# A change to a kernel

A Trainium2 kernel in raw Bass. Each change is traced through the code before it is run; then its result is given, and at the end why.

## The inputs

From the reference program:

~~~python
kernel_name = 'mk_gnn_ffn_d1_gnn_r8_6b59af'
~~~

The reference program's inputs, by name, type and shape:

~~~text
x: float32 [1250, 512]
src: int32 [20000]
dst: int32 [20000]
L0_gnn_Wq: float32 [512, 2048]
L0_gnn_bq: float32 [2048]
L0_gnn_Wk: float32 [512, 2048]
L0_gnn_bk: float32 [2048]
L0_gnn_Wv: float32 [512, 2048]
L0_gnn_bv: float32 [2048]
L0_gnn_Wskip: float32 [512, 2048]
L0_gnn_bskip: float32 [2048]
L0_gnn_Wlin: float32 [2048, 512]
L0_gnn_blin: float32 [512]
L0_gnn_gamma: float32 [512]
L0_gnn_beta: float32 [512]
L0_ffn_and_w1: float32 [160, 160]
L0_ffn_and_b1: float32 [160]
L0_ffn_and_w2: float32 [160, 160]
L0_ffn_and_b2: float32 [160]
L0_ffn_or_w1: float32 [160, 160]
L0_ffn_or_b1: float32 [160]
L0_ffn_or_w2: float32 [160, 160]
L0_ffn_or_b2: float32 [160]
L0_ffn_xor_w1: float32 [160, 160]
L0_ffn_xor_b1: float32 [160]
L0_ffn_xor_w2: float32 [160, 160]
L0_ffn_xor_b2: float32 [160]
~~~

## The kernel

This version passes the check below. Parts that the changes do not touch are left out, as marked.

~~~python
from contextlib import ExitStack
import numpy as np
import concourse.bass as bass
from concourse import mybir
F32 = mybir.dt.float32
F32R = mybir.dt.float32r
BF16 = mybir.dt.bfloat16
F16 = mybir.dt.float16
I32 = mybir.dt.int32
U16 = mybir.dt.uint16
U8 = mybir.dt.uint8
ALU = mybir.AluOpType
ACT = mybir.ActivationFunctionType
AX_X = mybir.AxisListType.X
N = 1250
E = 20000
D = 512
H = 4
P = 128
R = 125
NT = N // R
ET = E // R
KC = D // P
GT = 2
GC = GT * R
NG = NT // GT
RESULTS = 3
RING = 6
MARGIN = 2
SCALE = 1.0 / float(np.sqrt(D))
MASKED = 1.0e30
EPS = 1e-5
BANK = 512
HID = 160
FEAT = 6
ROUND = 12582912.0
LO_HI_OUT = 80
G_PROD, M_PROD, K_PROD = range(3)
LAST_G = 3 * (H - 1)
COLS = [(0, 512), (512, 512), (1024, N - 1024)]
PLANES = 3
NP = -(-N // PLANES)
PT_GROUPS = [(0, 4), (4, 4), (8, 2)]
def window(d):
    share = ET // NT
    return range(max(0, share * d - MARGIN), min(ET, share * (d + 1) + MARGIN))
def part(d, i):
    w = window(d)
    return w[len(w) * i // KC:len(w) * (i + 1) // KC]
def operands(p):
    h, kind = divmod(p, 3)
    return [5 * h + 2 * kind + i for i in range(2 if kind < K_PROD else 1)]
def graph_layer(nc, x, src, dst, weights, bias_cols, blin, gamma, beta, mlp_w1, mlp_w2, mlp_b2, out):
    mats = nc.dram_tensor("products", [2 * H, P, 2, KC, D], F32).ap()
    with ExitStack() as ctx:
        at = [(nc.sbuf_base + 63) // 64 * 64]
        sizes = {F32: 4, F32R: 4, I32: 4, BF16: 2, F16: 2, U16: 2}
        def put(name, shape, dt):
            t = nc.alloc_sbuf_tensor_at(name, shape, dt, offset=at[0])
            at[0] += (int(np.prod(shape[1:])) * sizes[dt] + 31) // 32 * 32
            return t
        def sem(name):
            return ctx.enter_context(nc.semaphore(name))
# ... lines 64 to 87 left out
        nib_id = put("nib_id", [P, 16], F32)
# ... lines 89 to 95 left out
        small = ones
# ... lines 97 to 125 left out
        tT = [put(f"tT{i}", [P, 2, KC, GC], F32R) for i in range(2)]
        pT = [put(f"pT{i}", [P, 2, NT, R], F32R) for i in range(2)]
        y = put("y", [P, 2, NT, D], F32R)
        maskb = put("maskb", [P, N], BF16)
        prob = [put(f"prob{i}", [P, N], F32) for i in range(2)]
        assert at[0] <= nc.sbuf_usable_end, at[0] - nc.sbuf_usable_end
        featT = put("featT", [FEAT, 2, R], F32)
        assert at[0] <= nc.sbuf_usable_end, at[0] - nc.sbuf_usable_end
        at[0] = arena
        gamma_bc = put("gamma_bc", [P, D], F32)
        beta_bc = put("beta_bc", [P, D], F32)
        w2_bc = put("w2_bc", [P, 3 * HID], F32)
        w1_sb = put("w1_sb", [FEAT, 3 * HID], F32)
        b2_bc = put("b2_bc", [P, 3], F32)
        xres = put("xres", [P, D], F32)
        xz = [put(f"xz{i}", [P, D], F32) for i in range(RESULTS)]
        assert at[0] <= arena + 2 * KC * D * 4, at[0] - arena
        ps_s = ctx.enter_context(nc.psum_tensor("ps_s", [P, 3 * BANK], F32))
        ps_t = ctx.enter_context(nc.psum_tensor("ps_t", [P, 2, BANK], F32))
        ps_o = ctx.enter_context(nc.psum_tensor("ps_o", [P, BANK], F32))
        ps_r = ctx.enter_context(nc.psum_tensor("ps_r", [P, 2, BANK], F32))
        wbank = [ps_t[:, 0, :], ps_t[:, 1, :], ps_o[:, :], ps_r[:, 0, :]]
        ps_brow = ps_r[0:4, 1, :]
# ... lines 149 to 154 left out
        x_in, edges_in, bias_in, tail_in = sem("x_in"), sem("edges_in"), sem("bias_in"), sem("tail_in")
# ... lines 156 to 160 left out
        prod_done, prod_hi, prod_free = sem("prod_done"), sem("prod_hi"), sem("prod_free")
        ksplit_ready = sem("ksplit_ready")
        uv_done, uv_saved, uvT_done, g0_ready = sem("uv_done"), sem("uv_saved"), sem("uvT_done"), sem("g0_ready")
        cd_rows_done, cd_rows_saved = sem("cd_rows_done"), sem("cd_rows_saved")
        onehot_ready, onehot_used, packed_ready, count_saved = (sem("onehot_ready"), sem("onehot_used"),
                                                                sem("packed_ready"), sem("count_saved"))
        ln_var, ln_rstd, xn_ready = sem("ln_var"), sem("ln_rstd"), sem("xn_ready")
        xt_done, xt_hi, xt_free = sem("xt_done"), sem("xt_hi"), sem("xt_free")
        dve_step = sem("dve_step")
        pool_step = sem("pool_step")
        bias_parts, u_ready, cd_done, cd_ready, total_done, total_ready = (
            sem("bias_parts"), sem("u_ready"), sem("cd_done"), sem("cd_ready"), sem("total_done"),
            sem("total_ready"))
# ... lines 174 to 185 left out
        tail_step = sem("tail_step")
        h_var, h_rstd, h_norm, h_res = sem("h_var"), sem("h_rstd"), sem("h_norm"), sem("h_res")
        z_var, z_rstd, z_norm = sem("z_var"), sem("z_rstd"), sem("z_norm")
        feat_ready, featT_ready, z_final, o_ready = (sem("feat_ready"), sem("featT_ready"), sem("z_final"),
                                                     sem("o_ready"))
        block = ctx.enter_context(nc.Block())
        def last_use(n):
            h, m = divmod(n, 5)
            return 3 * h + (0, 0, 1, 2, 2)[m]
        fill = {}
# ... lines 196 to 207 left out
        def side_fills(last, k):
            if k % 2 and k < NT - 1:
                return [(fill[last, "t", k] + half, k // 2 + 1, half) for half in range(2)]
            if not last and k in (NT, NT + 1):
                return [(8 + k, 0, k - NT)]
            return []
        def rot(h, local):
            return 2 + 20 * h + local
        @block.sync
        def _(sp):
            sp.dma_start(edge_i[0:R, 0, :], src).then_inc(edges_in, 16)
            sp.dma_start(edge_i[0:R, 1, :], dst).then_inc(edges_in, 16)
            for n in range(5 * H):
                if n >= 2:
                    sp.wait_ge(split_ready[n % 2], n // 2)
                sp.dma_start(stage[n % 2][:], weights[n % 5][n // 5]).then_inc(stage_in[n % 2], 16)
                if n == 1:
                    sp.dma_start(bcol[:], bias_cols).then_inc(bias_in, 16)
                    sp.dma_start(acc[0:R, :, :], x.rearrange("(t p) n -> p t n", p=R)).then_inc(x_in, 16)
                    sp.dma_start(srow_bc[0:R, :], blin.partition_broadcast(R)).then_inc(bias_in, 16)
            sp.wait_ge(prod_done, 12 * H)
            for i in range(KC):
                sp.wait_ge(prod_out[i], 32 * H)
            sp.dma_start(gbuf[:].bitcast(F32), mats[0]).then_inc(g_in, 16)
            sp.dma_start(mbuf[:].bitcast(F32), mats[1]).then_inc(m_in, 16)
            for h in range(H - 1):
                sp.wait_ge(rot_done, rot(h, 10))
                sp.dma_start(mbuf[:].bitcast(F32), mats[2 * h + 3]).then_inc(m_in, 16)
                sp.wait_ge(rot_done, rot(h, 18))
                sp.dma_start(gbuf[:].bitcast(F32), mats[2 * h + 2]).then_inc(g_in, 16)
            sp.wait_ge(rot_done, rot(H - 1, 10))
            sp.dma_start(gamma_bc[0:R, :], gamma.partition_broadcast(R)).then_inc(tail_in, 16)
            sp.dma_start(beta_bc[0:R, :], beta.partition_broadcast(R)).then_inc(tail_in, 16)
            sp.dma_start(w2_bc[0:R, :], mlp_w2.partition_broadcast(R)).then_inc(tail_in, 16)
            sp.dma_start(b2_bc[0:R, :], mlp_b2.partition_broadcast(R)).then_inc(tail_in, 16)
            sp.dma_start(w1_sb[:], mlp_w1).then_inc(tail_in, 16)
            for t in range(NT + 4):
                if t < NT:
                    if t >= 1:
                        sp.wait_ge(h_res, t)
                    sp.dma_start(xres[0:R, :], x[R * t:R * t + R, :]).then_inc(xres_in, 16)
                if t >= 4:
                    done = t - 4
                    sp.wait_ge(o_ready, done + 1)
                    sp.dma_start(out[R * done:R * done + R, :],
                                 xz[done % RESULTS][0:R, :]).then_inc(out_done[done % RESULTS], 16)
            for i in range(RESULTS):
                sp.wait_ge(out_done[i], 16 * len(range(i, NT, RESULTS)))
        @block.gpsimd
        def _(pool):
            nc.gpsimd.iota(node_id[0:R, :], [[1, N]], base=0, channel_multiplier=0,
                           allow_small_or_imprecise_dtypes=True).then_inc(ids_ready, 1)
            nc.gpsimd.memset(ones[:], 1.0).then_inc(pool_step, 1)
            nc.gpsimd.memset(ident[:], 0.0).then_inc(pool_step, 1)
            nc.gpsimd.memset(sel[:], 0.0).then_inc(pool_step, 1)
            nc.gpsimd.memset(eps_pow[:], -0.5).then_inc(pool_step, 1)
            nc.gpsimd.memset(big[:], MASKED).then_inc(pool_step, 1)
            nc.gpsimd.memset(bpad[:].bitcast(F32), 0.0).then_inc(pool_step, 1)
            pool.wait_ge(pool_step, 6)
            nc.gpsimd.affine_select(out=ident[:], in_=ident[:], compare_op=ALU.not_equal, fill=1.0, base=0,
                                    pattern=[[-1, P]], channel_multiplier=1).then_inc(consts_ready, 1)
            nc.gpsimd.iota(bits_w[0:R, :], [[0, 4], [-1, 16]], base=16, channel_multiplier=0,
                           allow_small_or_imprecise_dtypes=True).then_inc(consts_ready, 1)
            nc.gpsimd.iota(nib_id[0:R, :], [[1, 16]], base=int(ROUND), channel_multiplier=0,
                           allow_small_or_imprecise_dtypes=True).then_inc(consts_ready, 1)
            nc.gpsimd.affine_select(out=sel[:, 0, :], in_=sel[:, 0, :], compare_op=ALU.is_ge, fill=1.0,
                                    base=-2, pattern=[[0, R]], channel_multiplier=1).then_inc(consts_ready, 1)
            nc.gpsimd.affine_select(out=sel[:, 1, :], in_=sel[:, 1, :], compare_op=ALU.is_ge, fill=1.0,
                                    base=1, pattern=[[0, R]], channel_multiplier=-1).then_inc(consts_ready, 1)
            def store_product(p, i):
                pool.wait_ge(prod_free, 4 * p + i + 1)
                pool.dma_start(mats[2 * (p // 3) + p % 3, :, :, i],
                               prod_parts[:, :, i, :].bitcast(F32)).then_inc(prod_out[i], 16)
            def split_lo(p):
                for n in operands(p):
                    if n % 2:
                        pool.wait_ge(hi_ready[1], n // 2 + 1)
                        nc.gpsimd.tensor_tensor(opnd[n % 4][1][:], stage[1][:], opnd[n % 4][0][:].bitcast(F32),
                                                ALU.subtract).then_inc(split_ready[1], 1)
            steps = [6]
            def link(ins):
                steps[0] += 1
                ins.then_inc(pool_step, 1)
                pool.wait_ge(pool_step, steps[0])
            def factors(t, ready):
                link(nc.gpsimd.tensor_scalar(veps[0:R, t], mv[0:R, t, 1], EPS, None, ALU.add))
                link(nc.gpsimd.tensor_tensor(rstd[0:R, t], veps[0:R, t], eps_pow[0:R, t], ALU.pow))
                link(nc.gpsimd.tensor_tensor(nmr[0:R, t], mv[0:R, t, 0], rstd[0:R, t], ALU.mult))
                nc.gpsimd.tensor_scalar(nmr[0:R, t], nmr[0:R, t], -1.0, None, ALU.mult).then_inc(ready, 1)
            split_lo(0)
            for p in range(3 * H):
                for i in range(KC):
                    if p % 3 != K_PROD:
                        store_product(p, i)
                    if i == 0 and p + 1 < 3 * H:
                        split_lo(p + 1)
                if p == 0:
                    pool.wait_ge(ln_var, 1)
                    factors(slice(0, NT), ln_rstd)
            pool.wait_ge(tail_in, 80)
            for k in range(2, NT + 6):
                if k - 2 < NT:
                    t = k - 2
                    pool.wait_ge(h_var, t + 1)
                    factors(slice(t, t + 1), h_rstd)
                    pool.wait_ge(h_norm, t + 1)
                    a = acc[0:R, t, :]
                    link(nc.gpsimd.tensor_tensor(a, a, gamma_bc[0:R, :], ALU.mult))
                    link(nc.gpsimd.tensor_tensor(a, a, beta_bc[0:R, :], ALU.add))
                    pool.wait_ge(xres_in, 16 * (t + 1))
                    nc.gpsimd.tensor_tensor(a, a, xres[0:R, :], ALU.add).then_inc(h_res, 1)
                if 0 <= k - 3 < NT:
                    pool.wait_ge(z_var, k - 2)
                    factors(slice(k - 3, k - 2), z_rstd)
                if 0 <= k - 6 < NT:
                    t = k - 6
                    pool.wait_ge(z_final, t + 1)
                    nc.gpsimd.tensor_tensor(xz[t % RESULTS][0:R, :], xz[t % RESULTS][0:R, :], acc[0:R, t, :],
                                            ALU.add).then_inc(o_ready, 1)
        @block.scalar
        def _(act):
            def split_hi(p, odd):
                for n in operands(p):
                    if n % 2 == odd:
                        act.wait_ge(stage_in[odd], 16 * (n // 2 + 1))
                        if n >= 4:
                            act.wait_ge(prod_done, 4 * last_use(n - 4) + 4)
                        nc.scalar.activation(opnd[n % 4][0][:], stage[odd][:], ACT.Copy).then_inc(hi_ready[odd], 1)
            def save_counts(d):
                act.wait_ge(onehot_used, sum(len(window(t)) for t in range(d + 1)))
                if d:
                    act.wait_ge(count_saved, (PLANES + 1) * d)
                nc.scalar.activation(packed[0:R, 0:NP], ps_s[0:R, 0:NP], ACT.Copy).then_inc(packed_ready, 1)
                act.wait_ge(packed_ready, d + 1)
                planes = packed[0:R, 0:NP].bitcast(U8).rearrange("p (n b) -> p b n", b=4)
                for b in range(PLANES + 1):
                    to = count[0:R, d, NP * b:NP * b + NP] if b < PLANES else onehot_src[0][0:R, NP + 1:2 * NP + 1]
                    nc.scalar.activation(to, planes[:, b, :], ACT.Copy,
                                         accum_out=planesum[0:R, d, b:b + 1]).then_inc(count_saved, 1)
            act.wait_ge(consts_ready, 1)
            nc.scalar.activation(ident_r[:], ident[:], ACT.Copy).then_inc(consts_ready, 1)
            def save_product_hi(p, i):
                h, kind = divmod(p, 3)
                if kind == K_PROD:
                    if h == H - 1:
                        act.wait_ge(prod_free, 4 * p + i + 1)
                        act.wait_ge(prod_out[i], 32 * H)
                        nc.scalar.activation(prod[0][:, i, :], acc[:, i, :], ACT.Copy).then_inc(prod_hi, 1)
                    return
                act.wait_ge(prod_done, 4 * p + i + 1)
                if p:
                    act.wait_ge(prod_out[i], 16 * (2 * h + kind))
                nc.scalar.activation(prod[0][:, i, :], wbank[i], ACT.Copy).then_inc(prod_hi, 1)
# ... lines 361 to 382 left out
            def mask(n, d):
                nc.scalar.activation(maskb[0:R, :], count[0:R, d, 0:N], ACT.Relu, scale=-MASKED,
                                     bias=big[0:R, 0:1]).then_inc(mask_ready, 1)
            def rotating_hi(h, local, kind, a):
                r = rot(h, local)
                act.wait_ge(rot_done, r + 1)
                if kind == "y":
                    nc.scalar.activation(y[0:R, 0, a, :], ps_r[0:R, local % 2, :], ACT.Copy).then_inc(rot_hi, 1)
                    return
                g, half, head = a
                for j in range(2):
                    c = 2 * half + j
                    ins = nc.scalar.activation(tT[g % 2][:, 0, c, :], ps_r[:, local % 2, GC * j:GC * j + GC],
                                               ACT.Identity, bias=g0[:, head, c:c + 1])
                ins.then_inc(rot_hi, 1)
            def pt_high(h, d, groups):
                for j in groups:
                    a, w = PT_GROUPS[j]
                    m = 3 * (NT * h + d) + j
                    act.wait_ge(pt_done, m + 1)
                    nc.scalar.activation(pT[d % 2][0:R, 0, a:a + w, :],
                                         ps_t[0:R, (3 * d + j) % 2, 0:w * R].rearrange("p (k r) -> p k r", k=w),
                                         ACT.Copy).then_inc(pt_hi, 1)
            def tail(k):
                if 0 <= k - 2 < NT:
                    t = k - 2
                    act.wait_ge(h_rstd, t + 1)
                    normed(acc[0:R, t, :], t, h_norm)
            def tail_result(k):
                if 0 <= k - 4 < NT:
                    t = k - 4
                    act.wait_ge(z_rstd, t + 1)
                    if t >= RESULTS:
                        act.wait_ge(out_done[t % RESULTS], 16 * (t // RESULTS))
                    normed(xz[t % RESULTS][0:R, :], t, z_norm)
            def normed(dst, t, ready):
                nc.scalar.activation(dst, acc[0:R, t, :], ACT.Identity, scale=rstd[0:R, t:t + 1],
                                     bias=nmr[0:R, t:t + 1]).then_inc(ready, 1)
# ... lines 421 to 449 left out
        def _(dve):
            steps = [0]
            def link(ins):
                steps[0] += 1
                ins.then_inc(dve_step, 1)
                dve.wait_ge(dve_step, steps[0])
            def split_lo(p):
                for n in operands(p):
                    if n % 2 == 0:
                        dve.wait_ge(hi_ready[0], n // 2 + 1)
                        nc.vector.tensor_tensor(opnd[n % 4][1][:], stage[0][:], opnd[n % 4][0][:].bitcast(F32),
                                                ALU.subtract).then_inc(split_ready[0], 1)
            made = [0]
            def onehots(d, some):
                for t in some:
                    i = made[0]
                    if i >= RING:
                        dve.wait_ge(onehot_used, i - RING + 1)
                    nc.vector.tensor_scalar(onehot_src[i % RING][0:R, 0:NP], node_id[0:R, 0:NP],
                                            edge_p[0:R, 0, t:t + 1], edge_p[0:R, 1, t:t + 1],
                                            ALU.is_equal, ALU.mult)
                    nc.vector.tensor_scalar(onehot_dst[i % RING][0:R, :], node_id[0:R, R * d:R * d + R],
                                            edge_f[0:R, 1, t:t + 1], None, ALU.is_equal).then_inc(onehot_ready, 1)
                    made[0] += 1
            def skip_lo(i):
                dve.wait_ge(prod_hi, 8 * H + i + 1)
                nc.vector.tensor_tensor(prod[1][:, i, :], acc[:, i, :], prod[0][:, i, :].bitcast(F32),
                                        ALU.subtract).then_inc(ksplit_ready, 1)
# ... lines 478 to 525 left out
            for p in range(3 * H):
# ... lines 527 to 530 left out
                if p == LAST_G + 2:
# ... lines 532 to 537 left out
                    nc.vector.tensor_tensor(u_parts[:, :, 1, :], u_full[:], u_parts[:, :, 0, :].bitcast(F32),
                                            ALU.subtract).then_inc(g0_ready, 1)
                for i in range(KC):
                    if p + 1 < NT:
# ... lines 542 to 568 left out
                if p == 1:
                    for t in range(NT):
                        dve.wait_ge(xt_hi, t + 1)
                        nc.vector.tensor_tensor(xT[1][:, :, R * t:R * t + R],
                                                wbank[t % 4][:, 0:KC * R].rearrange("p (k r) -> p k r", k=KC),
                                                xT[0][:, :, R * t:R * t + R].bitcast(F32),
                                                ALU.subtract).then_inc(xt_free, 1)
            dve.wait_ge(cd_done, 1)
            link(nc.vector.tensor_copy(cconst[0:R, :], ps_cc))
# ... lines 578 to 590 left out
            with dve.If(missed > 0):
                for d in range(NT):
                    def rows_again(t):
                        nc.vector.tensor_scalar(onehot_src[0][0:R, :], node_id[0:R, :],
                                                edge_f[0:R, 0, bass.ds(t, 1)], None, ALU.is_equal)
                        nc.vector.tensor_scalar(onehot_dst[0][0:R, :], node_id[0:R, R * d:R * d + R],
                                                edge_f[0:R, 1, bass.ds(t, 1)], None,
                                                ALU.is_equal).then_inc(again_ready, 1)
                    rows_again(0)
                    with dve.Fori(1, ET) as t:
# ... lines 601 to 605 left out
                dve.wait_ge(again_saved, NT)
            nc.vector.tensor_scalar(has[0:R, :], rowsum[0:R, :], 0.0, None, ALU.is_gt).then_inc(count_final, 1)
            dve.wait_ge(bcast_done, 1)
            nc.vector.tensor_copy(vrow_bc[0:R, :], ps_bcast[0]).then_inc(bcast_saved, 1)
# ... lines 610 to 613 left out
            for t in range(NT):
                dve.wait_ge(skip_done, t + 1)
                bank = ps_o[0:R, :] if t % 2 == 0 else ps_r[0:R, 0, :]
                nc.vector.scalar_tensor_tensor(out=acc[0:R, t, :], in0=vrow_bc[0:R, :], scalar=has[0:R, t:t + 1],
                                               in1=bank, op0=ALU.mult, op1=ALU.add).then_inc(skip_free, 1)
                dve.wait_ge(skip_free, t + 1)
                nc.vector.tensor_tensor(acc[0:R, t, :], acc[0:R, t, :], srow_bc[0:R, :],
                                        ALU.add).then_inc(acc_ready, 1)
            def rotating_lo(h, local, kind, a):
                highs = local if kind == "y" or h < H - 1 else NT + 2 * (a[0] - 1) + a[1]
                dve.wait_ge(rot_hi, rot(h, highs) + 1)
                if kind == "y":
                    nc.vector.tensor_tensor(y[0:R, 1, a, :], ps_r[0:R, local % 2, :],
                                            y[0:R, 0, a, :].bitcast(F32), ALU.subtract).then_inc(rot_free, 1)
                    return
                g, half, head = a
                for j in range(2):
                    c = 2 * half + j
                    ins = nc.vector.scalar_tensor_tensor(
                        out=tT[g % 2][:, 1, c, :], in0=ps_r[:, local % 2, GC * j:GC * j + GC],
                        scalar=g0[:, head, c:c + 1], in1=tT[g % 2][:, 0, c, :].bitcast(F32),
                        op0=ALU.add, op1=ALU.subtract)
                ins.then_inc(rot_free, 1)
            def pt_low(h, d, groups):
                for j in groups:
                    a, w = PT_GROUPS[j]
                    m = 3 * (NT * h + d) + j
                    dve.wait_ge(pt_hi, m + 1)
                    nc.vector.tensor_tensor(pT[d % 2][0:R, 1, a:a + w, :],
                                            ps_t[0:R, (3 * d + j) % 2, 0:w * R].rearrange("p (k r) -> p k r", k=w),
                                            pT[d % 2][0:R, 0, a:a + w, :].bitcast(F32),
                                            ALU.subtract).then_inc(pt_free, 1)
            def add_out(h, d):
                n = NT * h + d
                dve.wait_ge(out_ps, n + 1)
                dve.wait_ge(zinv_ready, n + 1)
                nc.vector.scalar_tensor_tensor(out=acc[0:R, d, :], in0=ps_o[0:R, :], scalar=zinv[0:R, d:d + 1],
                                               in1=acc[0:R, d, :], op0=ALU.mult, op1=ALU.add).then_inc(acc_ready, 1)
            tails = [0]
            def chain(ins):
                tails[0] += 1
                ins.then_inc(tail_step, 1)
                dve.wait_ge(tail_step, tails[0])
            def moments(t, src, ready):
                chain(nc.vector.bn_stats(stats[0:R, t, :], src))
                nc.vector.bn_aggr(mv[0:R, t, :], stats[0:R, t, :]).then_inc(ready, 1)
            s_bits = small[0:R, 0:64]
            s_nib = small[0:R, 0:4]
            s_top = small[0:R, 64:68]
            s_feat = small[0:R, 68:80].rearrange("p (r f) -> p r f", r=2)
            s_flag = small[0:R, 80:83]
            s_w = small[0:R, 83:86]
            s_tmp = small[0:R, 83:85]
            s_act = small[0:R, 86:87]
            s_y = small[0:R, 87:93].rearrange("p (r o) -> p r o", r=2)
            s_sel = small[0:R, 93:95]
            hot = small[0:R, 95:127]
            s_one = hot.rearrange("p (r j) -> p r j", r=2)
            def features(t):
                z = xz[t % RESULTS]
                dve.wait_ge(z_norm, t + 1)
                chain(nc.vector.scalar_tensor_tensor(out=s_bits, in0=z[0:R, 16:80], scalar=0.5,
                                                     in1=bits_w[0:R, :], op0=ALU.is_gt, op1=ALU.mult))
                chain(nc.vector.tensor_reduce(s_top, s_bits.rearrange("p (g j) -> p g j", g=4), AX_X, ALU.max))
                chain(nc.vector.tensor_scalar(s_nib, s_top, -1.0, 16.0, ALU.mult, ALU.add))
                nib = s_nib.rearrange("p (v r) -> p r v", r=2)
                top4 = s_top.rearrange("p (v r) -> p r v", r=2)
                nc.vector.scalar_tensor_tensor(out=s_feat[:, :, 0:2], in0=top4, scalar=0.0, in1=nib,
                                               op0=ALU.is_gt, op1=ALU.mult)
                nc.vector.tensor_copy(s_feat[:, :, 2:4], z[0:R, 2:4].unsqueeze(1).broadcast_to([R, 2, 2]))
                nc.vector.tensor_copy(s_feat[:, :, 4:5], z[0:R, 1:2].unsqueeze(1).broadcast_to([R, 2, 1]))
                nc.vector.memset(s_feat[:, :, 5:6], 1.0).then_inc(feat_ready, 1)
            def feat_copy(t):
                local = fill[True, "feat", t]
                dve.wait_ge(rot_done, rot(H - 1, local) + 1)
                nc.vector.tensor_copy(featT[:], ps_r[0:FEAT, local % 2, 0:2 * R].rearrange(
                    "p (r n) -> p r n", r=2)).then_inc(rot_free, 1)
            def results(t):
                z = xz[t % RESULTS]
                local = fill[True, "hid", t]
                for r in range(2):
                    dve.wait_ge(rot_done, rot(H - 1, local + r) + 1)
                    hid = ps_r[0:R, (local + r) % 2, 0:3 * HID]
                    chain(nc.vector.scalar_tensor_tensor(out=hid, in0=hid, scalar=0.0, in1=w2_bc[0:R, :],
                                                         op0=ALU.max, op1=ALU.mult))
                    nc.vector.tensor_reduce(s_y[:, r, :], hid.rearrange("p (o k) -> p o k", o=3), AX_X,
                                            ALU.add).then_inc(rot_free, 1)
                dve.wait_ge(rot_free, rot(H - 1, local + 1) + 1)
                ins = nc.vector.tensor_tensor(s_y, s_y, b2_bc[0:R, :].unsqueeze(1).broadcast_to([R, 2, 3]),
                                              ALU.add)
                chain(ins)
                chain(nc.vector.tensor_scalar(s_flag, z[0:R, 1:4], 0.5, None, ALU.is_gt))
                chain(nc.vector.tensor_scalar(s_act, s_flag[:, 0:1], -1.0, 1.0, ALU.mult, ALU.add))
                nc.vector.tensor_copy(s_w[:, 0:1], s_flag[:, 0:1])
                chain(nc.vector.tensor_tensor(s_w[:, 1:2], s_act, s_flag[:, 1:2], ALU.mult))
                chain(nc.vector.tensor_tensor(s_w[:, 2:3], s_act, s_w[:, 1:2], ALU.subtract))
                chain(nc.vector.tensor_tensor(s_y, s_y, s_w.unsqueeze(1).broadcast_to([R, 2, 3]), ALU.mult))
                chain(nc.vector.tensor_reduce(s_sel, s_y, AX_X, ALU.add))
                chain(nc.vector.tensor_scalar(s_sel, s_sel, 0.0, 15.0, ALU.max, ALU.min))
                chain(nc.vector.tensor_scalar(s_tmp, s_sel, ROUND, None, ALU.add))
                chain(nc.vector.tensor_reduce(s_act, s_flag, AX_X, ALU.max))
                chain(nc.vector.tensor_scalar(s_sel[:, 0:1], z[0:R, 0:1], 0.5, 2.0, ALU.is_ge, ALU.mult))
                chain(nc.vector.tensor_tensor(s_act, s_act, s_sel[:, 0:1], ALU.mult))
                for r in range(2):
                    ins = nc.vector.tensor_scalar(s_one[:, r, :], nib_id[0:R, :], s_tmp[:, r:r + 1],
                                                  s_act, ALU.is_equal, ALU.mult)
                chain(ins)
                o = z[0:R, LO_HI_OUT:LO_HI_OUT + 32]
                nc.vector.tensor_tensor(o, o, hot, ALU.add).then_inc(z_final, 1)
            def tail(k):
                if 0 <= k - 2 < NT:
                    dve.wait_ge(acc_ready, NT * H + k - 1)
                    moments(k - 2, acc[0:R, k - 2, :], h_var)
                if 0 <= k - 3 < NT:
                    dve.wait_ge(h_res, k - 2)
                    moments(k - 3, acc[0:R, k - 3, :], z_var)
                if 0 <= k - 5 < NT:
                    feat_copy(k - 5)
            for half in range(2):
                rotating_lo(0, half - 2, "t", (0, half, 0))
            for h in range(H):
                last = h == H - 1
                for t in range(NT):
                    rotating_lo(h, t, "y", t)
                if last:
                    dve.wait_ge(tail_in, 80)
                for d in range(NT + 7 if last else NT + 2):
                    n = NT * h + d
                    if 0 <= d - 2 < NT:
                        pt_low(h, d - 2, [2])
                    if d < NT:
                        dve.wait_ge(scores_done, n + 1)
# ... lines 746 to 753 left out
                        nc.vector.tensor_scalar(nbias[0:R, d:d + 1], cd[0:R, d, h:h + 1], shift[0:R, d:d + 1],
                                                SCALE, ALU.subtract, ALU.mult).then_inc(nbias_ready, 1)
                    if last and 0 <= d - 5 < NT:
                        features(d - 5)
                    for local, g, half in side_fills(last, d):
                        rotating_lo(h, local, "t", (g, half, h if g else h + 1))
                    if d < NT:
# ... lines 761 to 765 left out
                        nc.vector.tensor_scalar(zcl[0:R, d:d + 1], zsum[0:R, d:d + 1], 1.0e-30, None,
                                                ALU.max).then_inc(zcl_ready, 1)
                        dve.wait_ge(zcl_ready, n + 1)
                        nc.vector.reciprocal(zinv[0:R, d:d + 1], zcl[0:R, d:d + 1]).then_inc(zinv_ready, 1)
# ... lines 770 to 778 left out
        def _(pe):
            def mm3(out_, a, b, start, stop):
                nc.tensor.matmul(out_, a[0], b[0], start=start, stop=False)
                nc.tensor.matmul(out_, a[0], b[1], start=False, stop=False)
                return nc.tensor.matmul(out_, a[1], b[0], start=False, stop=stop)
# ... lines 784 to 813 left out
            def uv_parts(h, wq, wk):
                if h == 0:
                    pe.wait_ge(bias_parts, 1)
                for a, (w, b) in enumerate(((wq, 1), (wk, 0))):
                    for k in range(KC):
                        at = 2 * H * (KC * h + k)
                        for s in range(2):
                            ins = nc.tensor.matmul(ps_uv[:, a, :], bpad[:, b, at:at + 2 * H], w[s][:, k, :],
                                                   start=(h == 0 and k == 0 and s == 0),
                                                   stop=(h == H - 1 and k == KC - 1 and s == 1))
                if h == H - 1:
                    ins.then_inc(uv_done, 1)
            def bias_rows(h, wlin):
                for k in range(KC):
                    w = bpart[:, KC * h + k, :]
                    nc.tensor.matmul(ps_brow, w, wlin[0][:, k, :], start=(h == 0 and k == 0), stop=False)
                    if h == 0:
                        nc.tensor.matmul(ps_brow[:, P * k:P * k + P], w, ident_r[:], start=False, stop=False)
                    ins = nc.tensor.matmul(ps_brow, w, wlin[1][:, k, :], start=False,
                                           stop=(h == H - 1 and k == KC - 1))
                if h == H - 1:
                    ins.then_inc(brow_done, 1)
            def cd_by_rows():
                pe.wait_ge(g0_ready, 1)
                for c, w in COLS:
                    for k in range(KC):
                        for s in range(2):
                            ins = nc.tensor.matmul(ps_s[0:2 * H, c:c + w],
                                                   u_parts[:, k, :, :].rearrange("p s h -> p (s h)"),
                                                   xT[s][:, k, c:c + w], start=(k == 0 and s == 0),
                                                   stop=(k == KC - 1 and s == 1))
                ins.then_inc(cd_rows_done, 1)
            used = [0]
            def count_part(d, i):
                if d and i == 0:
                    pe.wait_ge(packed_ready, d)
                for t in part(d, i):
                    n = used[0]
                    pe.wait_ge(onehot_ready, n + 1)
                    nc.tensor.matmul(ps_s[0:R, 0:NP], onehot_dst[n % RING][0:R, :], onehot_src[n % RING][0:R, 0:NP],
                                     start=(t == window(d)[0]),
                                     stop=(t == window(d)[-1])).then_inc(onehot_used, 1)
                    used[0] += 1
# ... lines 857 to 880 left out
            for t in range(NT):
                nc.tensor.transpose(ps_s[0:R, 2 * H * t:2 * H * t + 2 * H], cd_rows[:, R * t:R * t + R],
                                    ident[0:2 * H, 0:2 * H])
            nc.tensor.matmul(ps_cc, ones[:, 0:R], bsum[:], start=True, stop=True).then_inc(cd_done, 1)
            pe.wait_ge(count_saved, (PLANES + 1) * NT)
            nc.tensor.matmul(ps_total, ones[0:R, 0:1], planesum[0:R].rearrange("p t b -> p (t b)"), start=True,
                             stop=True).then_inc(total_done, 1)
            pe.wait_ge(brow_saved, 1)
            nc.tensor.matmul(ps_bcast[0], sel[:, 0, :], rows, start=True, stop=True)
            nc.tensor.matmul(ps_bcast[1], sel[:, 1, :], rows, start=True, stop=True).then_inc(bcast_done, 1)
            def skip_tile(t):
                if t >= 2:
                    pe.wait_ge(skip_free, t - 1)
                o = ps_o[0:R, :] if t % 2 == 0 else ps_r[0:R, 0, :]
                for k in range(KC):
                    ins = mm3(o, [xT[s][:, k, R * t:R * t + R] for s in range(2)], [prod[s][:, k, :] for s in range(2)],
                              k == 0, k == KC - 1)
                ins.then_inc(skip_done, 1)
# ... lines 899 to 909 left out
                    def step(t, start, stop):
                        pe.wait_ge(again_ready, ET * d + t + 1)
                        for c, w in COLS:
                            ins = nc.tensor.matmul(ps_s[0:R, c:c + w], onehot_dst[0][0:R, :],
                                                   onehot_src[0][0:R, c:c + w], start=start, stop=stop)
                        ins.then_inc(again_used, 1)
# ... lines 916 to 921 left out
            def score_side(h, local, half, g, ready):
                r = rot(h, local)
                if r >= 2:
                    pe.wait_ge(rot_free, r - 1)
                for j in range(2):
                    c = 2 * half + j
                    for k in range(KC):
                        ins = mm3(ps_r[:, local % 2, GC * j:GC * j + GC],
                                  [gbuf[:, s, k, P * c:P * c + P] for s in range(2)],
                                  [xT[s][:, k, GC * g:GC * g + GC] for s in range(2)], k == 0, k == KC - 1)
                ins.then_inc(rot_done, 1)
# ... lines 933 to 946 left out
            def t_fill(h, d):
                return fill[h == H - 1, "t", d - 1] if d else -2
            def transposes(h, d, groups):
                n = NT * h + d
                pe.wait_ge(prob_ready, n + 1)
                for j in groups:
                    a, w = PT_GROUPS[j]
                    pe.wait_ge(pt_free, 3 * n + (1 if j == 2 else 0))
                    for k in range(w):
                        ins = nc.tensor.transpose(ps_t[0:R, (3 * d + j) % 2, R * k:R * k + R],
                                                  prob[d % 2][0:R, R * (a + k):R * (a + k) + R], ident[0:R, 0:R])
                    ins.then_inc(pt_done, 1)
            def outputs(h, d):
                n = NT * h + d
                pe.wait_ge(pt_free, 3 * n + 2)
                pe.wait_ge(acc_ready, NT + n)
                if d == 0:
                    pe.wait_ge(rot_free, rot(h, NT))
                for t in range(NT):
                    if t == PT_GROUPS[2][0]:
                        pe.wait_ge(pt_free, 3 * n + 3)
                    ins = mm3(ps_o[0:R, :], [pT[d % 2][0:R, s, t, :] for s in range(2)],
                              [y[0:R, s, t, :] for s in range(2)], t == 0, t == NT - 1)
                ins.then_inc(out_ps, 1)
# ... lines 971 to 978 left out
            for h in range(H):
# ... lines 980 to 988 left out
                for d in range(NT + 7 if last else NT + 2):
# ... lines 990 to 1002 left out
                    if last and 0 <= d - 6 < NT:
                        t = d - 6
                        for r in range(2):
                            local = fill[True, "hid", t] + r
                            pe.wait_ge(rot_free, rot(h, local) - 1)
                            if r == 0:
                                pe.wait_ge(tail_in, 80)
                                pe.wait_ge(rot_free, rot(h, fill[True, "feat", t]) + 1)
                            nc.tensor.matmul(ps_r[0:R, local % 2, 0:3 * HID], featT[:, r, :], w1_sb[:],
                                             start=True, stop=True).then_inc(rot_done, 1)
                    if 2 <= d < NT + 2:
                        outputs(h, d - 2)
                    if 0 <= d - 1 < NT:
                        transposes(h, d - 1, [0, 1])
                    if last and 0 <= d - 5 < NT:
                        t = d - 5
                        local = fill[True, "feat", t]
                        pe.wait_ge(rot_free, rot(h, local) - 1)
                        pe.wait_ge(feat_ready, t + 1)
                        for r in range(2):
                            ins = nc.tensor.transpose(ps_r[0:FEAT, local % 2, R * r:R * r + R],
                                                      small[0:R, 68 + FEAT * r:68 + FEAT * r + FEAT],
                                                      ident[0:R, 0:R])
                        ins.then_inc(rot_done, 1)
_INS = ["x", "src", "dst", "Wq", "Wk", "Wv", "Wlin", "Wskip", "biases", "blin", "gamma", "beta", "mlp_w1",
        "mlp_w2", "mlp_b2"]
def kernel(**inputs):
    import concourse.bacc as _bacc
    from concourse.bass_utils import run_bass_kernel_spmd as _run
    def g(name):
        return np.ascontiguousarray(inputs[name])
    def rows_first(w):
        return np.ascontiguousarray(w.reshape(H, KC, P, D).transpose(0, 2, 1, 3))
# ... lines 1036 to 1058 left out
    ap = {n: nc.dram_tensor(f"in_{n}", a.shape, mybir.dt.from_np(a.dtype), kind="ExternalInput").ap()
          for n, a in arrays.items()}
    out = nc.dram_tensor("out_0", (N, D), F32, kind="ExternalOutput").ap()
# ... lines 1062 to 1066 left out
~~~

## The check

Each version is built for the chip and then run in the instruction-level simulator with its race detector on. The run must end, and the outputs must be finite and agree with the reference within bounds. A version can fail by a data race, a semaphore race, a deadlock, NaN or inf, wrong values, a read of memory that it has not written, or a refusal by the build. The simulator fills memory that was never written with NaN and refuses most reads of bytes that still belong to an earlier tile.

## Change 1, to the kernel above

~~~diff
--- before.py
+++ after.py
@@ -129,16 +129,19 @@
         maskb = put("maskb", [P, N], BF16)
         prob = [put(f"prob{i}", [P, N], F32) for i in range(2)]
         assert at[0] <= nc.sbuf_usable_end, at[0] - nc.sbuf_usable_end
-        featT = put("featT", [FEAT, 2, R], F32)
+        feat3 = put("feat3", [P, 2, 3 * FEAT], F32R)
+        featT = put("featT", [3 * FEAT, 2, R], F32R)
+        row_mask = put("row_mask", [3 * FEAT, 2], F32)
         assert at[0] <= nc.sbuf_usable_end, at[0] - nc.sbuf_usable_end
         at[0] = arena
         gamma_bc = put("gamma_bc", [P, D], F32)
         beta_bc = put("beta_bc", [P, D], F32)
         w2_bc = put("w2_bc", [P, 3 * HID], F32)
-        w1_sb = put("w1_sb", [FEAT, 3 * HID], F32)
+        w1_parts = put("w1_parts", [3 * FEAT, 3 * HID], F32R)
         b2_bc = put("b2_bc", [P, 3], F32)
         xres = put("xres", [P, D], F32)
         xz = [put(f"xz{i}", [P, D], F32) for i in range(RESULTS)]
+        w1_raw = xz[2][0:3 * FEAT, 0:3 * HID]
         assert at[0] <= arena + 2 * KC * D * 4, at[0] - arena
         ps_s = ctx.enter_context(nc.psum_tensor("ps_s", [P, 3 * BANK], F32))
         ps_t = ctx.enter_context(nc.psum_tensor("ps_t", [P, 2, BANK], F32))
@@ -164,6 +167,7 @@
         cd_rows_done, cd_rows_saved = sem("cd_rows_done"), sem("cd_rows_saved")
         onehot_ready, onehot_used, packed_ready, count_saved = (sem("onehot_ready"), sem("onehot_used"),
                                                                 sem("packed_ready"), sem("count_saved"))
+        rows_marked, w1_ready = sem("rows_marked"), sem("w1_ready")
         ln_var, ln_rstd, xn_ready = sem("ln_var"), sem("ln_rstd"), sem("xn_ready")
         xt_done, xt_hi, xt_free = sem("xt_done"), sem("xt_hi"), sem("xt_free")
         dve_step = sem("dve_step")
@@ -240,7 +244,8 @@
             sp.dma_start(beta_bc[0:R, :], beta.partition_broadcast(R)).then_inc(tail_in, 16)
             sp.dma_start(w2_bc[0:R, :], mlp_w2.partition_broadcast(R)).then_inc(tail_in, 16)
             sp.dma_start(b2_bc[0:R, :], mlp_b2.partition_broadcast(R)).then_inc(tail_in, 16)
-            sp.dma_start(w1_sb[:], mlp_w1).then_inc(tail_in, 16)
+            for i in range(3):
+                sp.dma_start(w1_raw[FEAT * i:FEAT * i + FEAT, :], mlp_w1).then_inc(tail_in, 16)
             for t in range(NT + 4):
                 if t < NT:
                     if t >= 1:
@@ -304,7 +309,13 @@
                 if p == 0:
                     pool.wait_ge(ln_var, 1)
                     factors(slice(0, NT), ln_rstd)
-            pool.wait_ge(tail_in, 80)
+            pool.wait_ge(tail_in, 7 * 16)
+            link(nc.gpsimd.memset(row_mask[:, 0:1], 1.0))
+            for base, way in ((-FEAT, 1), (2 * FEAT - 1, -1)):
+                link(nc.gpsimd.affine_select(out=row_mask[:, 0:1], in_=row_mask[:, 0:1], compare_op=ALU.is_ge,
+                                             fill=0.0, base=base, pattern=[[0, 1]], channel_multiplier=way))
+            nc.gpsimd.tensor_scalar(row_mask[:, 1:2], row_mask[:, 0:1], -1.0, 1.0, ALU.mult,
+                                    ALU.add).then_inc(rows_marked, 1)
             for k in range(2, NT + 6):
                 if k - 2 < NT:
                     t = k - 2
@@ -659,34 +670,60 @@
                 nc.vector.bn_aggr(mv[0:R, t, :], stats[0:R, t, :]).then_inc(ready, 1)
             s_bits = small[0:R, 0:64]
             s_nib = small[0:R, 0:4]
+            hot = small[0:R, 0:32]
+            s_one = hot.rearrange("p (r j) -> p r j", r=2)
             s_top = small[0:R, 64:68]
             s_feat = small[0:R, 68:80].rearrange("p (r f) -> p r f", r=2)
             s_flag = small[0:R, 80:83]
-            s_w = small[0:R, 83:86]
-            s_tmp = small[0:R, 83:85]
-            s_act = small[0:R, 86:87]
-            s_y = small[0:R, 87:93].rearrange("p (r o) -> p r o", r=2)
-            s_sel = small[0:R, 93:95]
-            hot = small[0:R, 95:127]
-            s_one = hot.rearrange("p (r j) -> p r j", r=2)
+            s_act = small[0:R, 83:84]
+            s_y = small[0:R, 84:90].rearrange("p (r o) -> p r o", r=2)
+            s_sel = small[0:R, 90:92]
+            s_w = [small[0:R, 92 + 3 * i:95 + 3 * i] for i in range(2)]
+            s_gate = [small[0:R, 98 + i:99 + i] for i in range(2)]
+            def split_w1():
+                dve.wait_ge(tail_in, 7 * 16)
+                dve.wait_ge(rows_marked, 1)
+                chain(nc.vector.tensor_copy(w1_parts[:], w1_raw))
+                chain(nc.vector.tensor_tensor(w1_raw, w1_raw, w1_parts[:].bitcast(F32), ALU.subtract))
+                chain(nc.vector.tensor_scalar(w1_parts[:], w1_parts[:].bitcast(F32), row_mask[:, 1:2], None, ALU.mult))
+                nc.vector.scalar_tensor_tensor(out=w1_parts[:], in0=w1_raw, scalar=row_mask[:, 0:1],
+                                               in1=w1_parts[:].bitcast(F32), op0=ALU.mult,
+                                               op1=ALU.add).then_inc(w1_ready, 1)
             def features(t):
                 z = xz[t % RESULTS]
                 dve.wait_ge(z_norm, t + 1)
+                if t >= 2:
+                    dve.wait_ge(z_final, t - 1)
                 chain(nc.vector.scalar_tensor_tensor(out=s_bits, in0=z[0:R, 16:80], scalar=0.5,
                                                      in1=bits_w[0:R, :], op0=ALU.is_gt, op1=ALU.mult))
                 chain(nc.vector.tensor_reduce(s_top, s_bits.rearrange("p (g j) -> p g j", g=4), AX_X, ALU.max))
+                nc.vector.tensor_copy(s_feat[:, :, 2:4], z[0:R, 2:4].unsqueeze(1).broadcast_to([R, 2, 2]))
                 chain(nc.vector.tensor_scalar(s_nib, s_top, -1.0, 16.0, ALU.mult, ALU.add))
                 nib = s_nib.rearrange("p (v r) -> p r v", r=2)
                 top4 = s_top.rearrange("p (v r) -> p r v", r=2)
                 nc.vector.scalar_tensor_tensor(out=s_feat[:, :, 0:2], in0=top4, scalar=0.0, in1=nib,
                                                op0=ALU.is_gt, op1=ALU.mult)
-                nc.vector.tensor_copy(s_feat[:, :, 2:4], z[0:R, 2:4].unsqueeze(1).broadcast_to([R, 2, 2]))
                 nc.vector.tensor_copy(s_feat[:, :, 4:5], z[0:R, 1:2].unsqueeze(1).broadcast_to([R, 2, 1]))
-                nc.vector.memset(s_feat[:, :, 5:6], 1.0).then_inc(feat_ready, 1)
+                chain(nc.vector.memset(s_feat[:, :, 5:6], 1.0))
+                for r in range(2):
+                    ins = nc.vector.tensor_copy(feat3[0:R, r, 0:2 * FEAT].rearrange("p (i f) -> p i f", i=2),
+                                                s_feat[:, r, :].unsqueeze(1).broadcast_to([R, 2, FEAT]))
+                chain(ins)
+                nc.vector.tensor_tensor(feat3[0:R, :, 2 * FEAT:], s_feat, feat3[0:R, :, 0:FEAT].bitcast(F32),
+                                        ALU.subtract).then_inc(feat_ready, 1)
+                w = s_w[t % 2]
+                chain(nc.vector.tensor_scalar(s_flag, z[0:R, 1:4], 0.5, None, ALU.is_gt))
+                chain(nc.vector.tensor_scalar(s_act, s_flag[:, 0:1], -1.0, 1.0, ALU.mult, ALU.add))
+                nc.vector.tensor_copy(w[:, 0:1], s_flag[:, 0:1])
+                chain(nc.vector.tensor_tensor(w[:, 1:2], s_act, s_flag[:, 1:2], ALU.mult))
+                chain(nc.vector.tensor_tensor(w[:, 2:3], s_act, w[:, 1:2], ALU.subtract))
+                nc.vector.tensor_scalar(s_gate[t % 2], z[0:R, 0:1], 0.5, 2.0, ALU.is_ge, ALU.mult)
+                chain(nc.vector.tensor_reduce(s_act, s_flag, AX_X, ALU.max))
+                chain(nc.vector.tensor_tensor(s_gate[t % 2], s_act, s_gate[t % 2], ALU.mult))
             def feat_copy(t):
                 local = fill[True, "feat", t]
                 dve.wait_ge(rot_done, rot(H - 1, local) + 1)
-                nc.vector.tensor_copy(featT[:], ps_r[0:FEAT, local % 2, 0:2 * R].rearrange(
+                nc.vector.tensor_copy(featT[:], ps_r[0:3 * FEAT, local % 2, 0:2 * R].rearrange(
                     "p (r n) -> p r n", r=2)).then_inc(rot_free, 1)
             def results(t):
                 z = xz[t % RESULTS]
@@ -699,24 +736,15 @@
                     nc.vector.tensor_reduce(s_y[:, r, :], hid.rearrange("p (o k) -> p o k", o=3), AX_X,
                                             ALU.add).then_inc(rot_free, 1)
                 dve.wait_ge(rot_free, rot(H - 1, local + 1) + 1)
-                ins = nc.vector.tensor_tensor(s_y, s_y, b2_bc[0:R, :].unsqueeze(1).broadcast_to([R, 2, 3]),
-                                              ALU.add)
-                chain(ins)
-                chain(nc.vector.tensor_scalar(s_flag, z[0:R, 1:4], 0.5, None, ALU.is_gt))
-                chain(nc.vector.tensor_scalar(s_act, s_flag[:, 0:1], -1.0, 1.0, ALU.mult, ALU.add))
-                nc.vector.tensor_copy(s_w[:, 0:1], s_flag[:, 0:1])
-                chain(nc.vector.tensor_tensor(s_w[:, 1:2], s_act, s_flag[:, 1:2], ALU.mult))
-                chain(nc.vector.tensor_tensor(s_w[:, 2:3], s_act, s_w[:, 1:2], ALU.subtract))
-                chain(nc.vector.tensor_tensor(s_y, s_y, s_w.unsqueeze(1).broadcast_to([R, 2, 3]), ALU.mult))
+                chain(nc.vector.tensor_tensor(s_y, s_y, b2_bc[0:R, :].unsqueeze(1).broadcast_to([R, 2, 3]),
+                                              ALU.add))
+                chain(nc.vector.tensor_tensor(s_y, s_y, s_w[t % 2].unsqueeze(1).broadcast_to([R, 2, 3]), ALU.mult))
                 chain(nc.vector.tensor_reduce(s_sel, s_y, AX_X, ALU.add))
                 chain(nc.vector.tensor_scalar(s_sel, s_sel, 0.0, 15.0, ALU.max, ALU.min))
-                chain(nc.vector.tensor_scalar(s_tmp, s_sel, ROUND, None, ALU.add))
-                chain(nc.vector.tensor_reduce(s_act, s_flag, AX_X, ALU.max))
-                chain(nc.vector.tensor_scalar(s_sel[:, 0:1], z[0:R, 0:1], 0.5, 2.0, ALU.is_ge, ALU.mult))
-                chain(nc.vector.tensor_tensor(s_act, s_act, s_sel[:, 0:1], ALU.mult))
+                chain(nc.vector.tensor_scalar(s_sel, s_sel, ROUND, None, ALU.add))
                 for r in range(2):
-                    ins = nc.vector.tensor_scalar(s_one[:, r, :], nib_id[0:R, :], s_tmp[:, r:r + 1],
-                                                  s_act, ALU.is_equal, ALU.mult)
+                    ins = nc.vector.tensor_scalar(s_one[:, r, :], nib_id[0:R, :], s_sel[:, r:r + 1],
+                                                  s_gate[t % 2], ALU.is_equal, ALU.mult)
                 chain(ins)
                 o = z[0:R, LO_HI_OUT:LO_HI_OUT + 32]
                 nc.vector.tensor_tensor(o, o, hot, ALU.add).then_inc(z_final, 1)
@@ -736,7 +764,7 @@
                 for t in range(NT):
                     rotating_lo(h, t, "y", t)
                 if last:
-                    dve.wait_ge(tail_in, 80)
+                    split_w1()
                 for d in range(NT + 7 if last else NT + 2):
                     n = NT * h + d
                     if 0 <= d - 2 < NT:
@@ -1006,9 +1034,9 @@
                             local = fill[True, "hid", t] + r
                             pe.wait_ge(rot_free, rot(h, local) - 1)
                             if r == 0:
-                                pe.wait_ge(tail_in, 80)
+                                pe.wait_ge(w1_ready, 1)
                                 pe.wait_ge(rot_free, rot(h, fill[True, "feat", t]) + 1)
-                            nc.tensor.matmul(ps_r[0:R, local % 2, 0:3 * HID], featT[:, r, :], w1_sb[:],
+                            nc.tensor.matmul(ps_r[0:R, local % 2, 0:3 * HID], featT[:, r, :], w1_parts[:],
                                              start=True, stop=True).then_inc(rot_done, 1)
                     if 2 <= d < NT + 2:
                         outputs(h, d - 2)
@@ -1020,8 +1048,8 @@
                         pe.wait_ge(rot_free, rot(h, local) - 1)
                         pe.wait_ge(feat_ready, t + 1)
                         for r in range(2):
-                            ins = nc.tensor.transpose(ps_r[0:FEAT, local % 2, R * r:R * r + R],
-                                                      small[0:R, 68 + FEAT * r:68 + FEAT * r + FEAT],
+                            ins = nc.tensor.transpose(ps_r[0:3 * FEAT, local % 2, R * r:R * r + R],
+                                                      feat3[0:R, r, :].bitcast(F32),
                                                       ident[0:R, 0:R])
                         ins.then_inc(rot_done, 1)
 _INS = ["x", "src", "dst", "Wq", "Wk", "Wv", "Wlin", "Wskip", "biases", "blin", "gamma", "beta", "mlp_w1",
~~~

### Trace

1. The diff in order.
 - Buffers: new `feat3` [P,2,18] F32R and `row_mask` [18,2] F32. `featT` grows from 6 to 18 partitions and becomes F32R. `w1_sb` becomes `w1_parts` [18,480] F32R. `w1_raw` is a view of `xz[2]`, rows 0:18, columns 0:480.
 - Semaphores: new `rows_marked` and `w1_ready`.
 - sp: three w1 loads instead of one on `tail_in`.
 - Pool: wait 112 instead of 80, then builds `row_mask`.
 - DVE: scratch columns of `small` renumbered, with `hot` now at 0:32. New `split_w1`. `features` gains the split and the flag work. `feat_copy` takes 18 rows. `results` loses the flag work.
 - PE: waits on `w1_ready`, multiplies by `w1_parts`, transposes `feat3`.

2. Space. In the arena: 2048+2048+1920+1920+32+2048+3·2048 = 16160, against the asserted 16384. `w1_parts` has the 480·4 = 1920 bytes per partition that `w1_sb` had. Above the arena, `feat3` takes 144→160, `featT` keeps 1024 and `row_mask` takes 32. Growth is 192 bytes. The total depends on left-out buffers and cannot be formed.

3. `tail_in`. gamma, beta, w2 and b2 give 64, and three w1 loads give 48, so 112 = 7·16. Pool and DVE both wait for 112, the full sum, so partial DMA increments cannot satisfy it early. The PE wait of 80 is gone; its replacement `w1_ready` follows the DVE's 112. No old 80 remains in the printed lines.

4. The w1 loads write `xz[2]` at arena bytes 14112–16032. Is that space free? They are issued after `sp.wait_ge(rot_done, rot(H - 1, 10))`, the same wait that guards gamma and, in earlier heads, a reload of all of `mbuf`, whose [P,2,KC,D] size is the 16384 of the assert. The definition of `arena` is left out. The later owner is ACT, `normed(xz[2], 2, z_norm)`, behind `z_rstd >= 3`. That follows pool's `z_var >= 3`, which follows the DVE's third z `bn_aggr`, behind `split_w1` in the DVE's FIFO and behind its chained waits. ACT therefore cannot overwrite `w1_raw` before the split is done.

5. `row_mask` on Pool. The memset writes column 0 on all 18 rows. The first select keeps p−6≥0 and the second keeps 11−p≥0, other rows becoming 0. The existing `ident` line (not_equal, fill on the diagonal) confirms that a false comparison gets the fill. Column 0 is 1 on rows 6..11, and column 1 is 1−column 0. Each step but the last goes through `link`, whose counter starts at 6 and counts every linked increment, so each read waits for its producer. The last increments `rows_marked`.

6. `split_w1`. Copy: parts = rounded w. Subtract: raw = w−hi. Then parts = hi·(1−m), then parts = raw·m + parts. Rows 0–5 and 12–17 hold hi; rows 6–11 hold lo. The first three are chained, so every RAW and in-place step is waited for. Both tensor inputs and the pointer scalar start at partition 0, so the different-quadrant condition for Vector inputs in the Trainium skill does not arise. The last write goes to F32R, so PE reads a rounded operand.

7. Algebra of the product. The copy writes `feat3` columns 0:12 as hi,hi and the subtraction writes 12:18 as lo. Against the rows hi,lo,hi the sum is f_hi·w_hi + f_hi·w_lo + f_lo·w_hi, the same three terms as `mm3`. K = 18 on both operands, M = 125, N = 480 ≤ 512 in one bank, start and stop both true. F32R stationary tiles of 125 columns already occur in `skip_tile`. The output is F32 PSUM.

8. Transposes. The input is `feat3[0:R, r, :].bitcast(F32)` [125,18], the identity is [125,125] F32, and the output is `ps_r[0:18, ..]` at columns 0:125 and 125:250. `feat_copy` reads 18×250 and writes F32R, rounding values already rounded. Rows 125..127 of `feat3` are never read.

9. Does the new `dve.wait_ge(z_final, t - 1)` deadlock? The DVE makes `z_final` itself in `results`, whose call is left out. Its position has to follow from printed order.
 - PE at d issues hid(d−6), then feat(d−5) at the end. At d=7 two "t" sides follow feat(1) of d=6.
 - The DVE frees the sides of d=7 immediately after `features(2)`. `rot_free` is a plain count, so frees must follow issue order. `feat_copy(1)` therefore has to occur by DVE iteration 6, meaning `tail(6)` in iteration 6.
 - hid(0) was issued at d=6 before feat(1), so `results(0)` must precede that copy: `results(d-6)` in iteration d. Its operands also need PE's hid(d−6).
 - First trip: `features(2)` at d=7 waits for 1, from `results(0)` at d=6. Middle: `features(5)` at d=10 waits for 4, from `results(3)` at d=9. Last: `features(9)` at d=14 waits for 8, from `results(7)` at d=13.
 Each awaited increment is earlier in the queue. A `results(d-7)` placement would hang, but the passing kernel's counts would then already be wrong. `range(NT + 7)` merely leaves a spare trip.

10. Aliasing of `hot` and `s_bits`/`s_nib`. `features(t)` writes 0:64 after the `z_final` wait, so `results(t-2)`'s read of `hot` is finished. `results(t-1)` follows in iteration d and writes 0:32. The last reader of `s_nib` is the s_feat product, before the chained memset, so it is finished as well. `s_nib` overwrites `s_bits` only after the chained reduce.

11. Other scratch: flag 80:83, act 83, y 84:90, sel 90:92, w 92:98, gate 98:100, all disjoint and inside the old extent of 127. `s_w[t%2]` and `s_gate[t%2]` are written by `features(t)` and read by `results(t)`, with `features(t+1)` between them using the other half. Reuse is by `features(t+2)`, whose wait is `z_final >= t+1`, exactly `results(t)` done. `s_flag` and `s_act` are private to `features`.

12. Chains inside `features`. The early copy into `s_feat[:, :, 2:4]` touches columns no pending instruction reads. The chained memset waits behind all `s_feat` writes; `chain(ins)` behind both `feat3` copies; then the subtraction signals `feat_ready`. The w2 subtraction is chained before `s_act` is overwritten, and the chained reduce also covers the first gate write.

13. `feat3` reuse. `features(t)` overwrites it after `feat_copy(t-1)`, which waited for `rot_done` of the transposes of t−1. `featT` reuse: `feat_copy(t)` follows `results(t-1)`, which waited for both hid matmuls of t−1.

14. `results`. Bias, weights, reduce, clamp and `ROUND` are unchanged in value; `s_sel` is rounded in place, chained. The gate equals max(flags)·2·(z0≥0.5), as before. `xz` stays live, since its reuse waits on `out_done` after `z_final`.

15. Start-up cycle. DVE waits on Pool's `rows_marked`; Pool before that waits only on `tail_in`, which sp issues after the y matmuls of the last head. The DVE has freed those before `split_w1`. No new cycle appears.

16. Weighing. No fault was found. The riskiest access is the DVE's own `z_final` wait with `hot` over `s_bits`; the rot order of step 9 closes it. Second is the borrowed `xz[2]`, closed by `act.wait_ge(z_rstd, t + 1)`. What remains open is 192 bytes of SBUF and the three-term product's precision before rounding to integers. The forecast is a pass.

Verdict before the run: it passes the check (chance of passing: 87 in 100).

### Result

The version passed the check.

## Why change 1 passed

A near version failed with a data race:

~~~text
RaceCondition: Single-core race (core 0)
WRITE(ones_66) without proper synchronization with prior op READ(ones_66) which is DVE instruction #1450, but this WRITE is only synchronized with DVE instructions through #1449.
Prior Instruction I-4371 : DVE TensorTensor wait:S[tail_step]>=186 out=[dt.float32@xz1_140_set+80:[[512, 125], [1, 32]]] in=[dt.float32@xz1_140_set+80:[[512, 125], [1, 32]], dt.float32@ones_66_set:[[128, 125], [1, 32]]] op=AluOpType.add  update:S[z_final]++1
[cut]
~~~

From that version to this one:

~~~diff
--- before.py
+++ after.py
@@ -693,4 +693,6 @@
                 z = xz[t % RESULTS]
                 dve.wait_ge(z_norm, t + 1)
+                if t >= 2:
+                    dve.wait_ge(z_final, t - 1)
                 chain(nc.vector.scalar_tensor_tensor(out=s_bits, in0=z[0:R, 16:80], scalar=0.5,
                                                      in1=bits_w[0:R, :], op0=ALU.is_gt, op1=ALU.mult))
~~~

The place most likely to break is `hot`, moved to `small[0:R, 0:32]`, where `s_bits = small[0:R, 0:64]` also lies; the code sets `small = ones`. The last add of `results`, `nc.vector.tensor_tensor(o, o, hot, ALU.add).then_inc(z_final, 1)`, reads `hot` and increments `z_final`, not `tail_step`. A later `chain` wait covers it only if a chained instruction stands between it and the overwrite.

The near version lacks `dve.wait_ge(z_final, t - 1)`. The message names I-4371, that add, as the reader of `ones_66` and says the write is ordered only through the DVE instruction before it. Its `tail_step` wait of 186 counts out as 3 (`split_w1`) + 9·11 (`features`) + 8·8 (`results`) + 20 (`moments`), so this is `results(7)`, in agreement with `xz1`. The unnamed writer is likely `features(9)`'s `s_bits`. No `moments` remain by then; for earlier tiles they likely stood between. The added wait asks for `z_final >= 8`, exactly `results(7)`.

The rule, that on the DVE a same-engine overwrite needs proper synchronization with the earlier read, comes from the message. Before the change, `hot` at 95:127 did not overlap `s_bits`.

On a chip. No chip run of this version is shown, and a pass in the simulator leaves that open.

The trace in hindsight. The forecast was right. Step 10 decided it: it named `hot` over `s_bits` and the `z_final` wait that orders the read before the overwrite; step 16 ranked it riskiest.

Step 15 is false: "Pool before that waits only on `tail_in`". Pool also waits earlier on `pool_step`, `prod_free`, `hi_ready` and `ln_var`, and on `pool_step` again in the `row_mask` links. None of these awaits `split_w1`, so no cycle follows.

Steps 2, 4 and 9 leaned on left-out lines: the SBUF total, the definition of `arena`, and the call of `results`. The pass settles that the 192 bytes fit, that the new wait does not hang, and that the three-term product is precise enough for these inputs.

To carry over. When scratch columns are overlaid on one engine, check that the last reader of the old contents is covered by a wait before the first overwrite, also on the last trips, where instructions that supplied a covering wait have run out.
